# A change to a kernel

A Trainium2 kernel in Tile. Each change is traced through the code before it is run; then its result is given, and at the end why.

## The inputs

From the reference program:

~~~python
kernel_name = 'mk_xattn_ffn_d4_seqx_r4_9437e5'
~~~

The reference program's inputs, by name, type and shape:

~~~text
x: float32 [16, 256, 256]
ctx_1024: float32 [16, 256, 256]
mask_BxS2_ik0: int32 [16, 256]
L0_xattn_Wq: float32 [256, 256]
L0_xattn_Wk: float32 [256, 256]
L0_xattn_Wv: float32 [256, 256]
L0_ffn_Wg: float32 [8, 256]
L0_ffn_ln_scale: float32 [8, 256]
L0_ffn_ln_bias: float32 [8, 256]
L0_ffn_W1: float32 [8, 256, 64]
L0_ffn_b1: float32 [8, 64]
L0_ffn_W2: float32 [8, 64, 256]
L0_ffn_b2: float32 [8, 256]
L1_xattn_w_q: float32 [256, 256]
L1_xattn_w_kv: float32 [256, 512]
L1_xattn_w_proj: float32 [256, 256]
L1_xattn_b_proj: float32 [256]
L1_xattn_g_x: float32 [256]
L1_xattn_b_x: float32 [256]
L1_xattn_g_kv: float32 [256]
L1_xattn_b_kv: float32 [256]
L1_ffn_Wg: float32 [256, 16]
L1_ffn_W1: float32 [16, 256, 1024]
L1_ffn_A1: float32 [16, 256, 16]
L1_ffn_B1: float32 [16, 16, 1024]
L1_ffn_W2: float32 [16, 1024, 256]
L1_ffn_A2: float32 [16, 1024, 16]
L1_ffn_B2: float32 [16, 16, 256]
L2_xattn_Wq: float32 [256, 256]
L2_xattn_bq: float32 [256]
L2_xattn_Wk: float32 [256, 256]
L2_xattn_bk: float32 [256]
L2_xattn_Wv: float32 [256, 256]
L2_xattn_bv: float32 [256]
L2_xattn_Wo: float32 [256, 256]
L2_xattn_bo: float32 [256]
L2_ffn_ln1_w: float32 [256]
L2_ffn_c_attn_w: float32 [256, 768]
L2_ffn_c_proj_w: float32 [256, 256]
L2_ffn_ln2_w: float32 [256]
L2_ffn_router_w: float32 [256, 8]
L2_ffn_w1: float32 [256, 4096]
L2_ffn_w2: float32 [4096, 256]
L3_xattn_g1: float32 [256]
L3_xattn_b1: float32 [256]
L3_xattn_g2: float32 [256]
L3_xattn_b2: float32 [256]
L3_xattn_Wq: float32 [256, 512]
L3_xattn_Wkv: float32 [256, 1024]
L3_xattn_Wout: float32 [512, 256]
L3_xattn_bout: float32 [256]
L3_ffn_weight: float32 [256, 256]
L3_ffn_bias: float32 [256]
~~~

## The kernel

This version passes the check below. Parts that the changes do not touch are left out, as marked.

~~~python
from contextlib import ExitStack, contextmanager
import ml_dtypes
import numpy as np
import concourse.bass as bass
import concourse.tile as tile
from concourse import bass_isa, mybir
F32 = mybir.dt.float32
BF16 = mybir.dt.bfloat16
BF = ml_dtypes.bfloat16
I32 = mybir.dt.int32
U32 = mybir.dt.uint32
AF = mybir.ActivationFunctionType
# ... lines 13 to 16 left out
P = 128
B = 16
S = 256
D = 256
NI = S // P
NC = D // P
# ... lines 23 to 25 left out
MASK_FILL = -1e9
# ... lines 27 to 29 left out
def bcast(ap, axis, n):
    ap = ap.unsqueeze(axis)
    shape = list(ap.shape)
    shape[axis] = n
# ... lines 34 to 36 left out
class Stack:
    def __init__(self, ctx, tc, aps):
        self.ctx, self.tc, self.nc, self.a = ctx, tc, tc.nc, aps
        pool = lambda name, bufs, **kw: ctx.enter_context(tc.tile_pool(name=name, bufs=bufs, **kw))
        self.keep = pool("keep", 1)
        self.aw = pool("aw", 1)
        self.small = pool("small", 2)
        self.uid = 0
        self.dram = pool("dram", 1, space=bass.MemoryType.DRAM)
        self.x, self.ready, self.chores = [], None, []
        self.fetches, self.puts = [], []
        self.sides, self.ps_side = [], None
    def side(self, n=10**6, keep=0):
        for _ in range(min(n, len(self.sides) - keep)):
            self.sides.pop(0)()
    def side_sums(self):
        if self.ps_side is not None:
            return self.tile(self.ps_side, [P, 2, S], "side")
# ... lines 55 to 60 left out
    def psum(self, big, out, one):
        with ExitStack() as ctx:
            pool = lambda name, bufs: ctx.enter_context(
                self.tc.tile_pool(name=self.name(name), bufs=bufs, space=bass.MemoryType.PSUM)
# ... lines 65 to 67 left out
    def tile(self, pool, shape, tag, dtype=F32):
        return pool.tile(shape, dtype, tag=tag, name=self.name(tag))
    def constants(self):
# ... lines 71 to 85 left out
        self.vs = []
        for n in range(3):
            v = self.tile(self.keep, [P, NI, 16, 32], f"v{n}")
            nc.gpsimd.memset(v, 1.0)
            self.vs.append(v)
# ... lines 91 to 98 left out
    def loaded(self, key, shape, dtype=F32):
        t = self.tile(self.keep, shape, key, dtype)
        self.nc.scalar.dma_start(t, self.a[key])
        return t
    def load_rows(self, first, behind):
        nc = self.nc
        for b in range(first, behind):
            t = self.tile(self.keep, [P, NI, D], f"x{b}")
            nc.sync.dma_start(t, self.a["x"][b].rearrange("(i p) d -> p i d", p=P))
            self.x.append(t)
    def context(self, pool, b):
        t = self.tile(pool, [P, NI, D], "ctx")
        self.nc.sync.dma_start(t, self.a["ctx_1024"][b].rearrange("(i p) d -> p i d", p=P))
        return t
    def column(self, pool, key, n):
        t = self.tile(pool, [P, n], key)
        self.nc.sync.dma_start(t, self.a[key])
        return t
    def row(self, pool, key, n=D):
        t = self.tile(pool, [1, n], key)
        self.nc.sync.dma_start(t, self.a[key])
        return t
    def row_all(self, pool, key, n=D):
        t = self.tile(pool, [P, n], key)
        self.nc.sync.dma_start(t, self.a[key].partition_broadcast(P))
        return t
    def matrix(self, pool, src, tag, n):
        t = self.tile(pool, [P, src.shape[0] // P, n], tag)
        self.nc.sync.dma_start(t, src.rearrange("(c p) n -> p c n", p=P))
        return t
# ... lines 129 to 147 left out
    def centred(self, pool, src, mv, r, tag):
        t = self.tile(pool, [P, NI, D], tag)
# ... lines 150 to 156 left out
    def transposed(self, src, dst, scale=None, shift=None, ps=None):
        nc = self.nc
        if ps is None:
            ps = self.tile(self.ps_1, [P, NC, S], "ps1")
# ... lines 161 to 165 left out
        if scale is None:
            nc.scalar.copy(dst, ps)
            return
        for c in range(NC):
            nc.scalar.activation(
                dst[:, c, :], ps[:, c, :], AF.Identity,
                bias=0.0 if shift is None else shift[:, c : c + 1], scale=scale[:, c : c + 1],
            )
    PLANS = {
        "L0": (
            "pv3-1 r-2 turn_x+2 neg1+0",
            "q0+2 quotients1-1 r-2",
            "r-2 turn_c+2 pv0+0 load+4",
            "negT1+0 k0+2 q1+2",
            "pv1+0 r-2 x_stats+3",
            "turn_o-1 neg0+1 k1+2 v0+2 r-2",
            "pv2+0 x_norm+3 negT0+1",
            "quotients0+0 chores+0 v1+2 r-1",
        ),
        "L1": (
            "results+3 r-2 pv3-1",
            "results+3 quotients1-1 results+3 neg1+0 r-2 load+2 q0+2",
            "r-2 negT1+0",
            "q1+2 pv0+0",
            "x_stats+3 pv1+0 neg0+1",
            "turn_o-1 r-2 r-2 negT0+1",
            "pv2+0 p0-1 quotients0+0 x_norm+3",
            "p1-1 r-1 chores+0 turn_x+3",
        ),
        "L2": (
            "pv3-1 results+3 turn_x+2",
            "neg1+0 q+2 results+3 results+3",
            "negT1+0 x_stats+3 load+2 pv0+0",
            "quotients1-1",
            "pv1+0 x_norm+3 neg0+1",
# ... lines 201 to 204 left out
        "L2f": (
            "pv3-1 turn_x+2 r-2",
            "q0+2 r-2 quotients1-1 neg1+0 turn_c+2",
            "r-2 pv0+0",
            "negT1+0 k0+2 q1+2",
            "x_stats+3 pv1+0 k1+2 neg0+1 r-2",
            "turn_o-1 negT0+1 v0+2 r-2 quotients0+0",
            "inner-1 pv2+0 p0-1 x_norm+3",
            "p1-1 r-1 chores+0 v1+2",
        ),
    }
    def attention16(self, plan, *, after=None, **how):
        nc, tc = self.nc, self.tc
        self.how = how
        plan = [[(p[:-2], int(p[-2:])) for p in step.split()] for step in self.PLANS[plan]]
        with ExitStack() as ctx:
            pool = lambda name, bufs: ctx.enter_context(
                tc.tile_pool(name=self.name(name), bufs=bufs, reuse_waits="tile")
            )
            self.att1, self.att, self.att3 = pool("a1", 1), pool("a2", 2), pool("a3", 3)
            self.pTs, self.att6 = pool("a4", 4), pool("a6", 6)
            ctx.enter_context(self.psum(*how.get("banks", (2, 1, 3))))
            self.own, self.inner = how.get("own", False), how.get("inner", False)
            self.is_causal, self.masked = how.get("causal", False), how.get("masked", False)
# ... lines 229 to 234 stand in the diff
                if "rows" in how:
                    how["rows"]()
                self.ps_spare, self.v_free = (self.ps_big, "psb"), (2,)
                if self.ready:
# ... lines 239 to 245 stand in the diff
                        self.scores(at(it), at(it + 1), s)
                        self.side(1 if it < 0 else 10**6 if it < B - 1 else 0)
                        if later is not None and (it, s) == (B - 1, 1):
                            self.sides, self.v_free = later.pieces(), (1, 2)
                        if it >= B - 1 and self.sides:
                            self.side(1)
                        for piece, lag in plan[s]:
# ... lines 253 to 259 stand in the diff
                                if jobs:
                                    if at(it + 1):
                                        self.in_step(at(it + 1), s)
                                    jobs.pop(0)()
                    for go in self.fetches:
                        go()
                    self.fetches = []
                while self.puts:
                    self.puts.pop(0)()
        self.ready = None
    def in_step(self, wm, s):
        t, e, jj = s // 4, s // 2 % 2, s % 2
        self.nc.gpsimd.tensor_copy(self.spot, wm["max"][0:1, t, 0, 2 * (1 - jj), e, 0:1])
    def do_load(self, w):
        b, dma = w["b"], self.nc.sync.dma_start
        if self.ahead:
            w["k"] = self.tile(self.att3, [P, 2, S], "k")
            dma(w["k"], self.ahead.k[b])
            w["v"] = self.vs[b % 3]
            dma(w["v"], self.ahead.v[b])
            if self.masked:
                w["fill"] = self.tile(self.att3, [P, 2, S], "fill", BF16)
                dma(w["fill"], self.ahead.fill[b])
        elif not self.own and b > 1:
            w["ctx"] = self.context(self.att, b)
    def do_r(self, w):
        if self.after is not None:
            if "after" not in w:
                w["after"] = self.after(w["b"], w.get("inner", self.x[w["b"]]))
# ... lines 289 to 292 left out
                w["results"] = self.ready.combine(w["b"])
            for _ in range(3):
                next(w["results"], None)
    def do_x_stats(self, w):
        w["mv"] = self.mean_var(self.att6, self.x[w["b"]], "x")
        w["xr"] = self.rstd(self.att, w["mv"], "x", self.how.get("q_twice", False))
        if self.inner:
            w["r"] = self.rstd(self.att6, w["mv"], "y")
    def do_x_norm(self, w):
        xs, o_add = self.x[w["b"]], self.how.get("o_add")
        w["xn"] = self.centred(self.att, xs, w["mv"], w["xr"], "xn")
        if o_add is not None:
            self.nc.gpsimd.tensor_tensor(xs, xs, bcast(o_add, 1, NI), ALU.add)
    def do_turn_x(self, w):
        w["xT"] = self.tile(self.att1, [P, NC, S], "xT")
        self.transposed(w["xn"], w["xT"], self.how.get("q_scale"), self.how.get("q_shift"))
    def do_turn_c(self, w):
        w["cT"] = w["xT"]
        if not self.own:
            w["cT"] = self.tile(self.att1, [P, NC, S], "cT")
            self.transposed(w["ctx"], w["cT"])
    def do_q(self, w, t=None):
        if t is None:
# ... lines 316 to 322 stand in the diff
            return
        q, qo = self.tile(self.att3, [P, 2, S], "q"), self.tile(self.att3, [P, 2, S], "qo")
        w["q"] = q, qo
        if "q_add" in how:
            nc.vector.tensor_tensor(q, ps, bcast(how["q_add"], 2, S), ALU.add)
            nc.scalar.activation(qo, q, AF.Copy, scale=self.odd)
        elif how.get("relu"):
            nc.vector.tensor_scalar(q, ps, 0.0, None, ALU.max)
            nc.vector.tensor_scalar(qo, ps, 0.0, self.odd, ALU.max, ALU.mult)
        else:
            nc.vector.tensor_copy(q, ps)
            nc.scalar.activation(qo, ps, AF.Copy, scale=self.odd)
    def do_k(self, w, t):
        nc, how = self.nc, self.how
        ps = self.half(w, "psk", how["wk"], w["cT"], t)
        if t == 0:
            return
        k = w["k"] = self.tile(self.att3, [P, 2, S], "k")
        if how.get("relu"):
            nc.scalar.activation(k, ps, AF.Relu)
        else:
            nc.scalar.copy(k, ps)
    def half(self, w, key, m, src, t):
        if t == 0:
            w[key] = self.tile(self.ps_1, [P, 2, S], "ps1")
        for c in range(NC):
            self.nc.tensor.matmul(
                w[key][:, t, :], m[:, c, t * P : (t + 1) * P], src[:, c, :], start=c == 0, stop=c == NC - 1
            )
        return w[key]
    def half_of_rows(self, w, key, src, m, i):
        if i == 0:
            w[key] = self.tile(self.ps_1, [P, NI, D], "ps1")
        for c in range(NC):
            self.nc.tensor.matmul(
                w[key][:, i, :], src[:, c, i * P : (i + 1) * P], m[:, c, :], start=c == 0, stop=c == NC - 1
            )
        return w[key]
    def do_v(self, w, i):
        nc, how = self.nc, self.how
        ps = self.half_of_rows(w, "psv", w["cT"], how["wv"], i)
        if i == 0:
            return
        v = w["v"] = self.vs[w["b"] % 3]
        heads = lambda t: t.rearrange("p i (h d) -> p i h d", h=16)
        into, part = v[:, :, :, 0:16], heads(ps)
        if how.get("relu"):
            nc.scalar.activation(into, part, AF.Relu)
        else:
            nc.scalar.copy(into, part)
    def scores(self, we, wm, s):
        nc, causal, masked, scale = self.nc, self.is_causal, self.masked, self.how["scale"]
        t, e, jj = s // 4, s // 2 % 2, s % 2
        rows = lambda j: slice(32 * j, 32 * j + (32 if e else 16))
        group = lambda j: slice(32 * j, 32 * j + 32)
        if we:
            pe = self.tile(self.ps_big, [P, 2, NI, S], "psb")
        if wm:
            pm = self.tile(self.ps_big, [P, 2, NI, S], "psb")
        for i in range(NI):
            at = slice(i * P, (i + 1) * P)
            for u in range(2):
                if we:
                    j = 2 * jj + u
                    q, k = we["q"][e], we["k"]
                    lo = i * P if causal else 0
                    nc.tensor.matmul(
                        pe[:, u, i, lo:S], k[rows(j), t, at], q[rows(j), t, lo:S], start=True, stop=False
                    )
                if wm:
# ... lines 393 to 395 left out
                    nc.tensor.matmul(
                        pm[:, u, i, 0:hi], q[rows(j), t, at], k[rows(j), t, 0:hi], start=True,
                        stop=not (causal or masked),
                    )
                if we:
                    j = 2 * jj + u
                    sel = self.sel[:, e, :] if not masked else we["fill"][:, e, at]
# ... lines 403 to 411 left out
            if wm and causal:
                for g in range(4):
                    for u in range(2):
                        rows_of = group(2 * (1 - jj) + u)
                        nc.tensor.matmul(
                            pm[:, u, i, at], self.parts[rows_of, g], self.causal[rows_of, g], start=False, stop=g == 3
                        )
        if we:
            pT = self.tile(self.pTs, [P, 2, NI, S], "pT")
            we["pT", s] = pT
            if not causal:
                nc.scalar.activation(pT, pe, AF.Exp, scale=scale)
            else:
                for i in range(NI):
                    nc.scalar.activation(
                        pT[:, :, i, i * P : S], pe[:, :, i, i * P : S], AF.Exp, scale=scale
# ... lines 428 to 451 left out
    def do_negT(self, w, t):
        nc = self.nc
        ps = self.tile(self.ps_1, [P, S], "ps1", BF16)
        for i in range(NI):
            nc.tensor.transpose(ps[:, i * P : (i + 1) * P], self.negs[t][:, i, :], self.ident_b)
        negT = self.tile(self.att3, [P, S], f"negT{t}", BF16)
        nc.scalar.copy(negT, ps)
        w.setdefault("negT", {})[t] = negT
    def do_pv(self, w, g):
# ... lines 461 to 473 left out
        if e == 1:
            uT = self.tile(self.att1, [P, 2, S], "uT")
            nc.scalar.copy(uT, po)
            w["uT", t] = uT
    def do_quotients(self, w, t):
        nc = self.nc
        if t == 0:
            w["o"] = self.tile(self.att1, [P, NI, D], "o")
        ps = self.tile(self.ps_1, [P, NI, 2, P], "ps1")
# ... lines 483 to 490 left out
    def do_turn_o(self, w):
        if "wo" not in self.how:
            self.nc.vector.tensor_tensor(self.x[w["b"]], self.x[w["b"]], w["o"], ALU.add)
            return
        w["oT"] = self.tile(self.att1, [P, NC, S], "oT")
        self.transposed(w["o"], w["oT"])
    def do_inner(self, w):
        if self.inner:
            w["inner"] = self.centred(self.att, self.x[w["b"]], w["mv"], w["r"], "inner")
    def do_p(self, w, i=None):
        if i is None:
            self.do_p(w, 0)
            return self.do_p(w, 1)
        if "wo" not in self.how:
            return
        ps = self.half_of_rows(w, "pso", w["oT"], self.how["wo"], i)
        if i == 1:
            rows = w.get("inner", self.x[w["b"]])
            self.nc.vector.tensor_tensor(rows, ps, rows, ALU.add)
    def weights16(self, name, out=True):
        keys = ("wq", "wk", "wv") + (("wo",) if out else ())
        return {k: self.matrix(self.aw, self.a[name + k], k, D) for k in keys}
# ... lines 513 to 522 left out
    def attention64(self, *, after, **how):
        nc, tc = self.nc, self.tc
        self.how, self.after = how, after
        plan = [[(p[:-2], int(p[-2:])) for p in step.split()] for step in self.PLAN64]
        with ExitStack() as ctx:
            pool = lambda name, bufs, **kw: ctx.enter_context(
                tc.tile_pool(name=self.name(name), bufs=bufs, reuse_waits="tile", **kw)
# ... lines 530 to 533 left out
            with tc.manual_schedule(engines=ALL):
                work = [{"b": b, "P": {}, "PT": {}, "oT": None} for b in range(B)]
                at = lambda b: work[b] if 0 <= b < B else None
# ... lines 537 to 557 left out
    def load64(self, w, t):
        ahead, dma = self.how["ahead"], self.nc.sync.dma_start
# ... lines 560 to 582 left out
        w["xT"] = self.tile(self.att1, [P, NC, S], "xT")
        self.transposed(w["xn"], w["xT"], self.how["q_scale"], self.how["q_shift"])
    def half64(self, m, src, t):
        ps = self.tile(self.ps_1, [P, 2, S], "ps1")
# ... lines 587 to 610 left out
        p, pm = self.tile(self.pTs, [P, 2, NI, S], "P"), w.pop(("pm", t))
# ... lines 612 to 638 left out
        po = self.tile(self.ps_1, [P, S], "ps1")
# ... lines 640 to 646 left out
    def p64(self, w, i):
        nc, xs, wo = self.nc, self.x[w["b"]][:, i, :], self.how["wo"]
        ps = self.tile(self.ps_1, [P, D], "ps1")
# ... lines 650 to 653 left out
        return {k: self.tile(pool, [P, 4 if k == "wo" else NC, D if k == "wo" else HN * HD], k) for k in ("wq", "wk", "wv", "wo")}
    def loads64(self, w, name):
        return [
            lambda k=k: self.nc.sync.dma_start(w[k], self.a[name + k].rearrange("(c p) n -> p c n", p=P)) for k in w
        ]
    def layer0(self):
        nc, tc, a = self.nc, self.tc, self.a
        with ExitStack() as ctx:
            own = ctx.enter_context(tc.tile_pool(name="l0", bufs=1))
            w = self.weights16("L0_", out=False)
            r = Routed(self, own, e=8, k=1, run=8, hidden=64, gate="L0_wg", tag="L0")
            t = {}
            def weights(one):
# ... lines 667 to 669 left out
                for key in ("ls", "lb"):
                    t[key] = self.tile(one, [P, NC, 8], key)
                    nc.sync.dma_start(t[key], a["L0_" + key].rearrange("(c p) e -> p c e", p=P))
# ... lines 673 to 676 left out
            def scaled(one):
                both = self.tile(one, [P, 8, NC * 64 + 1], "w1b")
                nc.vector.memset(both, 0.0)
                for c in range(NC):
                    nc.vector.tensor_tensor(
                        both[:, :, c * 64 : (c + 1) * 64], t["w1"][:, c], bcast(t["ls"][:, c], 2, 64), ALU.mult
                    )
                ps = self.tile(self.ps_1, [64, 8], "ps1")
# ... lines 685 to 690 left out
                nc.vector.tensor_tensor(both[0:64, :, NC * 64], ps, t["b1"], ALU.add)
                nc.sync.dma_start(r.w1.rearrange("(e p) n -> p e n", p=P), both)
            def after(b, rows):
                mv = self.mean_var(self.att, rows, "i")
                rs = self.rstd(self.att, mv, "i", True)
                yield
                xn = self.centred(self.att, rows, mv, rs, "rn")
                yield
                yield from r.route(self.att, b, xn)
            self.begin1()
            with tc.tile_pool(name="l0w", bufs=1) as one:
                load = lambda first: lambda: self.load_rows(first, min(first + 4, B))
                clear, *zeros = r.clear(one)
                self.chores += [load(4), r.constants, clear, r.begin, lambda: weights(one), load(8)]
                self.chores += [load(12), self.load1, *zeros]
# ... lines 706 to 708 left out
                self.attention16("L0", relu=True, scale=0.25, after=after, later=self.ahead1, rows=lambda: self.load_rows(1, 4), **w)
            self.next_weights = {k: self.matrix(self.aw, a["L1_" + k], k, D) for k in ("wq", "wo")}
            with self.low_rank1():
                r.experts(AF.Gelu, head=(14, 10), each=1, keep=10, sides=True)
    def begin1(self):
        self.held1 = ExitStack()
        self.right = lambda name, bufs, held=self.held1: held.enter_context(
            self.tc.tile_pool(name=name, bufs=bufs, side="right")
        )
        one, a = self.right("l1a", 1), self.a
        w = {k: self.tile(one, [P, NC, D], k) for k in ("wk", "wv")}
        scale, shift = self.tile(one, [P, 2], "gkv"), self.tile(one, [P, 2], "bkv")
        def load1():
            for k in ("wk", "wv"):
                self.nc.sync.dma_start(w[k], a["L1_" + k].rearrange("(c p) n -> p c n", p=P))
            self.nc.sync.dma_start(scale, a["L1_gkv"])
            self.nc.sync.dma_start(shift, a["L1_bkv"])
        self.load1 = load1
        self.ahead1 = Ahead(self, self.right, "L1", **w, norm=True, scale=scale, shift=shift, masked=True)
    @contextmanager
    def low_rank1(self):
        nc, a = self.nc, self.a
        own = self.right("l1", 1)
        r = self.routed1 = Routed(self, own, e=16, k=4, run=4, hidden=1024, gate="L1_wg", tag="L1")
        with ExitStack() as held:
            lora = self.right("lora", 3, held)
            def load(e):
                def go():
                    nc.sync.dma_start(r.w2[:, e], a["L1_w2"][e].rearrange("(f p) d -> p f d", p=P))
                return go
            def low_rank(e, half):
                at = slice(half * 512, half * 512 + 512)
                t = {}
                def read():
# ... lines 743 to 745 left out
                    nc.sync.dma_start(t["w1"], a["L1_w1"][e, :, at].rearrange("(c p) f -> p c f", p=P))
# ... lines 747 to 771 left out
            pieces, self.sides = self.sides, []
            pieces.insert(6, r.begin)
            sums = [low_rank(e, half) for e in range(4) for half in range(2)]
            self.sides += [sums[0][0], sums[1][0]]
            for n, (_, first, second) in enumerate(sums):
                if n % 2 == 0:
                    self.sides.append(load(n // 2))
                self.sides += [*pieces[:2], *(read for read, *_ in sums[n + 2 : n + 3]), first, second]
                del pieces[:2]
            self.sides += pieces
            yield
    def layer1(self):
        r, w = self.routed1, self.next_weights
        with self.held1:
            self.held2 = ExitStack()
            pool = lambda name, bufs: self.held2.enter_context(self.tc.tile_pool(name=name, bufs=bufs))
            one = pool("l2x", 1)
            kv = {k: self.matrix(self.aw, self.a["L2_" + k], k, D) for k in ("wk", "wv")}
            self.ahead2 = Ahead(
                self, pool, "L2", **kv, k_add=self.column(one, "L2_bk", 2), v_add=self.row_all(one, "L2_bv")
            )
            with self.tc.tile_pool(name="l1x", bufs=1) as own:
                col = lambda key: self.column(own, key, 2)
                def after(b, rows):
                    mv = self.mean_var(self.att, rows, "i")
                    rs = self.rstd(self.att, mv, "i")
                    yield
                    xn = self.centred(self.att, rows, mv, rs, "rn")
                    yield
                    yield from r.route(self.att, b, xn)
                self.attention16(
                    "L1", scale=0.25, q_twice=True, q_scale=col("L1_gx"), q_shift=col("L1_bx"), masked=True,
                    o_add=self.row_all(own, "L1_bo"), after=after, ahead=self.ahead1, later=self.ahead2, **w,
# ... lines 805 to 823 stand in the diff
            )
            def load(e):
                def go():
                    at = slice(e * 512, e * 512 + 512)
                    nc.sync.dma_start(r.w2[:, e], a["L2f_w2"][at, :].rearrange("(f p) d -> p f d", p=P))
                return go
            self.chores += [r.constants, *(load(e) for e in range(3)), r.begin, *(load(e) for e in range(3, 8)), *loads]
            def after(b, rows):
                mv = self.mean_var(self.att, rows, "i")
                rs = self.rstd(self.att, mv, "i")
                yield
                xn = self.centred(self.att, rows, mv, rs, "rn")
# ... lines 836 to 852 stand in the diff
        with self.held3, self.tc.tile_pool(name="l3", bufs=1) as own:
            col = lambda key: self.column(own, key, 2)
            def after(b, rows):
                mv = self.mean_var(self.att, rows, "i")
                rs = self.rstd(self.att, mv, "i")
                yield
                xn = self.centred(self.att, rows, mv, rs, "rn")
                yield
                xnT = self.xnT[:, b]
                self.transposed(xn, xnT)
                yield
                nc.vector.tensor_reduce(
                    self.x_maxes[:, b : b + 1], xnT, AX.XY, ALU.max, apply_absolute_value=True
                )
                yield
            self.attention64(
                after=after, scale=0.125, q_scale=col("L3_g1"), q_shift=col("L3_b1"),
                o_add=self.row_all(own, "L3_bo"), ahead=self.ahead3, **w,
            )
    def fp8_scale(self, pool, sums, amax, tag):
        nc = self.nc
        row = self.tile(sums, [P, 2, S], "ps1")[0:1, 0, 0:P]
        nc.tensor.transpose(row, amax, self.ident)
# ... lines 876 to 882 left out
    def fp8_rounded(self, pool, src, s, s20, dst, n):
        nc = self.nc
        t, big = self.tile(pool, [P, NC, n], "t8"), self.tile(pool, [P, NC, n], "big8")
        nc.scalar.activation(big, src, AF.Copy, scale=s20)
        nc.scalar.activation(t, src, AF.Copy, scale=s)
# ... lines 888 to 892 left out
    def layer3(self, out, w):
        nc, tc = self.nc, self.tc
        with ExitStack() as ctx:
            pool = lambda name, bufs: ctx.enter_context(tc.tile_pool(name=name, bufs=bufs, reuse_waits="tile"))
            one = pool("q1", 1)
            self.xnT, self.x_maxes = self.tile(one, [P, B, NC, S], "xnT"), self.tile(one, [P, B], "x_maxes")
            wt, bias = self.tile(one, [P, NC, D], "w"), self.tile(one, [3, D], "bias")
# ... lines 900 to 902 left out
            wq = self.tile(one, [P, NC, D], "wq8", BF16)
            def scaled(sums, values, tag):
                n = values.shape[-1]
                ps = self.tile(sums, [P, 2, S], "ps1")[:, 0, 0:n]
                nc.tensor.matmul(ps, self.ones, values, start=True, stop=True)
                all_ = self.tile(one, [P, n], tag + "all")
# ... lines 909 to 911 left out
            def load():
                nc.sync.dma_start(wt, self.a["L3_w"].rearrange("(c p) n -> p c n", p=P))
            def rounded():
                w_max = self.tile(one, [P, 1], "w_max")
                nc.vector.tensor_reduce(w_max, wt, AX.XY, ALU.max, apply_absolute_value=True)
                s, inv = self.fp8_scale(one, self.ps_1, w_max, "w")
                both = self.tile(one, [1, 2], "wboth")
                nc.vector.tensor_copy(both[:, 0:1], s)
                nc.vector.tensor_scalar(both[:, 1:2], s, 2.0 ** 20, None, ALU.mult)
                both = scaled(self.ps_1, both, "w")
                self.fp8_rounded(one, wt, both[:, 0:1], both[:, 1:2], wq, D)
                scales.append((both, inv))
            self.chores += [load, lambda: None, rounded]
            self.layer3_attention(w)
            two = pool("q2", 2)
            space = dict(space=bass.MemoryType.PSUM)
            sums, ps_1 = (ctx.enter_context(tc.tile_pool(name=n, bufs=b, **space)) for n, b in (("pss", 2), ("psq", 4)))
            with tc.manual_schedule(engines=ALL):
# ... lines 930 to 939 left out
                bias3 = self.tile(one, [3, D], "bias3", BF16)
                for n in range(3):
                    part = self.tile(one, [3, D], f"part{n}", BF16)
# ... lines 943 to 945 left out
                    at = self.ident[0:3, n : n + 1]
                    if n == 0:
                        nc.vector.tensor_scalar(bias3, part, at, None, ALU.mult)
                    else:
                        nc.vector.scalar_tensor_tensor(bias3, part, at, bias3, ALU.mult, ALU.add)
                def first(b):
                    xq = self.tile(two, [P, NC, S], "xq8", BF16)
                    self.fp8_rounded(two, self.xnT[:, b], three[:, 0:1], three[:, 1:2], xq, S)
                    return xq
                xq = first(0)
                for b in range(B):
                    ps = self.tile(ps_1, [P, NI, D], "psq")
                    for i in range(NI):
                        nc.tensor.matmul(ps[:, i, :], ones3, bias3, start=True, stop=False)
                        for c in range(NC):
                            nc.tensor.matmul(
                                ps[:, i, :], xq[:, c, i * P : (i + 1) * P], wq[:, c, :], start=False, stop=c == NC - 1
                            )
                    if b + 1 < B:
                        xq = first(b + 1)
                    o = self.tile(two, [P, NI, D], "o16", BF16)
                    nc.scalar.activation(o, ps, AF.Copy, scale=three[:, 2:3])
                    nc.vector.tensor_tensor(self.x[b], self.x[b], o, ALU.add)
                    nc.sync.dma_start(out[b].rearrange("(i p) d -> p i d", p=P), self.x[b])
    def run(self, out):
        self.load_rows(0, 1)
        self.constants()
        self.sent = self.tile(self.dram, [8 * Routed.region, D], "sent")
# ... lines 974 to 984 stand in the diff
        self.one, self.two, self.four = (pool(what, n) for what, n in (("ahead1", 1), ("ahead2", 2), ("ahead4", 4 if norm else 3)))
        self.lead = 4 if norm else 3
        self.wk, self.wv = wk, wv
        self.norm, self.scale, self.shift, self.k_add, self.v_add, self.masked = norm, scale, shift, k_add, v_add, masked
        self.nk = wk.shape[-1] // P
        dram = lambda shape, what, dtype=F32: [s.tile(s.dram, shape, f"{name}{what}{b}", dtype) for b in range(B)]
        self.k = dram([P, self.nk, S], "k")
        self.v = dram([P, NI, 16, 32] if self.nk == 2 else [P, NI, HN * HD], "v")
        if masked:
            self.fill = dram([P, 2, S], "fill", BF16)
    def pieces(self):
        work, calls = [{"b": b} for b in range(B)], []
        def go(*jobs):
            jobs = [(f, work[b], *more) for f, b, *more in jobs if 0 <= b < B]
            if jobs:
                calls.append(lambda: [f(w, *more) for f, w, *more in jobs])
        for b in range(-4, B):
            go((self.load, b + self.lead), (self.turn, b + 1))
            for h in range(self.nk // 2):
                go(*([(self.stats, b + 3)] if h == 0 else []), (self.keys, b, h))
            if self.nk == 2:
                go((self.norms, b + 2), (self.values, b))
            else:
                for i in range(NI):
                    go(*([(self.norms, b + 2)] if i == 0 else []), (self.values64, b, i))
        return calls
    def load(self, w):
        s = self.s
        w["ctx"] = s.context(self.four, w["b"])
        if self.masked:
            w["raw"] = self.mask(w["b"])
    def stats(self, w):
        if self.norm:
            w["mv"] = self.s.mean_var(self.four, w["ctx"], "c")
            w["r"] = self.s.rstd(self.four, w["mv"], "c")
    def norms(self, w):
        if self.norm:
# ... lines 1022 to 1034 left out
    def fills(self):
        s, raws, calls = self.s, {}, []
        for b in range(B):
            def load(b=b):
                raws[b] = self.mask(b)
# ... lines 1040 to 1046 left out
            calls += [load, make]
        return [calls[0], *(lambda c=calls[n : n + 2]: [f() for f in reversed(c)] for n in range(1, 2 * B - 1, 2)), calls[-1]]
    def turn(self, w):
        w["cT"] = self.s.tile(self.two, [P, NC, S], "cT")
        self.s.transposed(w["ctx"], w["cT"], self.scale, self.shift, self.s.side_sums())
    def keys(self, w, h):
        s, nc = self.s, self.s.nc
        if h == 0:
            w["k"] = s.tile(self.two, [P, self.nk, S], "k")
        k = w["k"][:, 2 * h : 2 * h + 2, :]
        ps = s.side_sums()
        for t in range(2):
            for c in range(NC):
                nc.tensor.matmul(
                    ps[:, t, :], self.wk[:, c, (2 * h + t) * P : (2 * h + t + 1) * P], w["cT"][:, c, :],
# ... lines 1062 to 1065 left out
        elif self.k_add is not None:
# ... lines 1067 to 1072 left out
    def values(self, w):
        s, nc = self.s, self.s.nc
        ps = s.side_sums()
        for i in range(NI):
            for c in range(NC):
                nc.tensor.matmul(
                    ps[:, i, :], w["cT"][:, c, i * P : (i + 1) * P], self.wv[:, c, :], start=c == 0, stop=c == NC - 1
                )
        v = s.vs[s.v_free[w["b"] % len(s.v_free)]]
        heads = lambda t: t.rearrange("p i (h d) -> p i h d", h=16)
        into, part = v[:, :, :, 0:16], heads(ps)
        if self.v_add is not None:
# ... lines 1085 to 1087 left out
        (nc.scalar if self.v_add is None else nc.sync).dma_start(self.v[w["b"]], v)
    def values64(self, w, i):
        s, nc = self.s, self.s.nc
        v = w["v"] = w.get("v", s.vs[s.v_free[w["b"] % len(s.v_free)]].rearrange("p i h d -> p i (h d)"))
        ps = s.side_sums().rearrange("p u n -> p (u n)")
        for c in range(NC):
            nc.tensor.matmul(ps, w["cT"][:, c, i * P : (i + 1) * P], self.wv[:, c, :], start=c == 0, stop=c == NC - 1)
# ... lines 1095 to 1097 left out
class Routed:
    rows = B * S
    region = rows + P
    most = 132
    def __init__(self, stack, pool, *, e, k, run, hidden, gate, tag, scale=None, w1=None):
        self.s, self.nc = stack, stack.nc
        self.e, self.k, self.run, self.hidden, self.scale = e, k, run, hidden, scale
        s, nc = stack, self.nc
        self.by_choice = run == e
        self.slots = k if self.by_choice else run
        self.asked = 2 if self.by_choice else 1
        self.tiles = self.rows * k * run // e // P + (run - 1 if self.by_choice else 0)
        self.all_tiles = self.tiles if self.by_choice else self.rows * min(k, run) // P + run - 1
        tile = lambda shape, name, dtype=F32: s.tile(pool, shape, name, dtype)
        keep = lambda shape, name, dtype=F32: s.tile(s.keep, shape, name + tag, dtype)
        self.small = hidden == 64
        self.nf = max(hidden // P, 1)
        self.groups, self.wide = max(hidden // 512, 1), min(hidden, 512)
        cols = NC * self.wide + self.small
        self.w1 = s.tile(s.dram, [run * self.groups * P, cols], "rw1" + tag) if w1 is None else w1
        if self.small:
            self.w2 = tile([hidden + 1, run, D], "rw2")
        else:
            self.w2 = tile([P, run, self.nf, D], "rw2")
        self.wg = tile([P, NC, e], "rwg")
        self.c, self.todo = {}, [(self.wg, s.a[gate].rearrange("(c p) e -> p c e", p=P))]
        def load(key, shape, dtype=F32, part=None):
            t = self.c[key] = tile(shape, key, dtype)
            src = s.a[f"{key}_{tag}"] if f"{key}_{tag}" in s.a else s.a[key]
            self.todo.append((t, src if part is None else src[:, 0:part]))
        load("c_below", [P, run, run])
        load("c_upto", [P, run, run])
        load("c_before", [P, P], BF16)
        load("c_ones_b", [P, P], BF16)
        load("c_jk", [P, 2])
        load("c_p", [P, 1])
        load("c_base", [P, run], part=run)
        self.next = tile([P, run], "next")
        n = self.rows // P
        self.pos = tile([P, n, self.slots], "pos")
        self.chosen = tile([P, n, self.slots, run if self.by_choice else 1], "chosen")
        self.gates = keep([P, n, self.slots], "gates")
        self.index = keep([P, n, self.slots], "index", I32)
        self.sent = s.sent
        self.results = s.results[0 : self.all_tiles * P, :]
        self.group, self.scatters = "scatters" + tag, []
        self.bound = run * self.region - 1
# ... lines 1145 to 1160 left out
        s, nc, e, k, run, slots, c = self.s, self.nc, self.e, self.k, self.run, self.slots, self.c
        tile = lambda shape, tag, dtype=F32: s.tile(pool, shape, tag, dtype)
        tt, ts, reduce = nc.vector.tensor_tensor, nc.vector.tensor_scalar, nc.vector.tensor_reduce
        xT = s.tile(s.att1, [P, NC, S], "rT")
        s.transposed(xn, xT, self.scale)
        yield
        lg = s.tile(s.ps_1, [P, NI, e], "ps1")
# ... lines 1168 to 1176 left out
        some = lg[:, :, 0:run]
# ... lines 1178 to 1197 left out
        ps = s.tile(s.ps_1, [P, 3, run], "ps1")
# ... lines 1199 to 1271 left out
        expert, before, most = tile("expert"), tile("before"), tile("most")
# ... lines 1273 to 1287 left out
    def indices(self, pool, rows, n, end):
# ... lines 1289 to 1291 left out
        shift, edge, more = tile([P, run], "shift"), tile([P, run], "edge"), tile([P, run], "more")
# ... lines 1293 to 1303 left out
        nr, slots = self.rows // P, self.slots
        if self.by_choice:
# ... lines 1306 to 1311 left out
            shift = of(shift, "of_shift")
# ... lines 1313 to 1315 left out
            more = of(more, "of_more")
            yield
            index = self.index.rearrange("p n k -> p (n k)")
        else:
            pos, index = self.pos, self.index
            shift, edge, more = bcast(shift, 1, nr), bcast(edge, 1, nr), bcast(more, 1, nr)
        at = tile(list(pos.shape), "at")
# ... lines 1323 to 1329 left out
    def experts(self, func, head=(0, 0), each=0, keep=0, sides=False):
# ... lines 1331 to 1340 left out
        with ExitStack() as ctx:
            pool = lambda name, bufs, **kw: ctx.enter_context(tc.tile_pool(name=s.name(name), bufs=bufs, **kw))
            one, two, four, eight = pool("r1", 1), pool("r2", 2), pool("r4", 4), pool("r8", 8)
            space = dict(space=bass.MemoryType.PSUM)
            w1s = pool("rw", 8 if self.small else 3 * self.groups)
            ps, ps1 = pool("rps", 2, **space), pool("rps1", 1 if sides else 2, **space)
# ... lines 1347 to 1351 left out
            done = s.tile(one, [P, run], "done")
            nc.vector.tensor_scalar(done, end, self.c["c_p"], None, ALU.is_le)
            first, expert = self.table(one, "p", done, [P, 1], self.c["c_p"], n, last, step)
            both = s.tile(one, [P, 3], "both")
# ... lines 1356 to 1371 left out
            def registers(t):
                if t % 8 == 0:
                    at = slice(t, min(t + 8, P))
# ... lines 1375 to 1388 left out
            def load(start):
                x = s.tile(eight, [P, D], "ex")
                go = nc.sync.dma_start(x, self.sent[bass.ds(start, P), :]).ins
                for put in self.scatters:
                    tc.add_manual_dep(go, put.name, DATA, reason="rows of any scatter")
                return x
# ... lines 1395 to 1410 left out
            def hiddens(t, ws, xT):
# ... lines 1412 to 1421 left out
                for g, w in enumerate(ws):
                    ph = s.tile(ps, [P, 4, P], "psh")
                    for f in range(4):
                        for c in range(NC):
                            at = c * self.wide + f * P
# ... lines 1427 to 1443 left out
            early, many = 6, self.tiles
# ... lines 1445 to 1479 left out
            more = nc.values_load(total, max_val=self.all_tiles, **limits)
            with tc.If(more > many):
# ... lines 1482 to 1484 left out
                done = s.tile(one, [1, left, run], "rdone")
# ... lines 1486 to 1491 left out
                with tc.For_i(0, left, 1) as t:
                    start = nc.values_load(late[:, 0, bass.ds(t, 1)], engines=[eng.SP], max_val=far, **limits)
                    place = nc.values_load(late[:, 1, bass.ds(t, 1)], engines=[eng.PE], max_val=most, **limits)
                    at = nc.values_load(late[:, 2, bass.ds(t, 1)], engines=[eng.SP], max_val=w1_most, **limits)
# ... lines 1496 to 1531 left out
def laid_out(i):
# ... lines 1533 to 1542 left out
    fill, col = 4.0 * MASK_FILL, np.zeros(P, np.float32)
# ... lines 1544 to 1548 left out
    above = np.arange(P)[None, :] > np.arange(P)[:, None]
# ... lines 1550 to 1573 left out
    for h in range(2):
        for n in range(2):
            at = slice(512 * h + 256 * n, 512 * h + 256 * n + 256)
# ... lines 1577 to 1612 left out
~~~

## The check

Each version is built for the chip and then run in the instruction-level simulator with its race detector on. The run must end, and the outputs must be finite and agree with the reference within bounds. A version can fail by a data race, a semaphore race, a deadlock, NaN or inf, wrong values, a read of memory that it has not written, or a refusal by the build. The simulator fills memory that was never written with NaN and refuses most reads of bytes that still belong to an earlier tile. Tile gives a tile its slot at its first write; tiles of one tag take their slots in the order in which the code first writes them, while other ready work may be reordered; a deadlock over slots is found when the kernel is built.

## Change 1, to the kernel above

~~~diff
--- before.py
+++ after.py
@@ -229,6 +229,10 @@
             self.after, self.ahead, later = after, how.get("ahead"), how.get("later")
             with tc.manual_schedule(engines=ALL):
                 work = [{"b": b} for b in range(B)]
+                early = how.get("early")
+                if early is not None:
+                    early.rest()
+                    work[: len(early.work)] = early.work
                 if not (self.own or self.ahead):
                     for b in range(2):
                         work[b]["ctx"] = self.context(self.att, b)
@@ -239,7 +243,7 @@
                     self.ready.standing(self.att1)
                 at = lambda b: work[b] if 0 <= b < B else None
                 lags = [lag for step in plan for _, lag in step]
-                for it in range(-max(lags), B - min(lags)):
+                for it in range(-1 if early else -max(lags), B - min(lags)):
                     if self.ready and self.ready.asked <= it + 4 < B:
                         self.fetches += self.ready.fetched(it + 4)
                     for s in range(8):
@@ -253,7 +257,7 @@
                             if piece == "chores":
                                 for _ in range(min(3, len(self.chores)) if it >= 0 else 0):
                                     self.chores.pop(0)()
-                            elif at(it + lag):
+                            elif at(it + lag) and piece not in at(it + lag).get("done", ()):
                                 getattr(self, "do_" + piece.rstrip("0123"))(at(it + lag), *map(int, piece[len(piece.rstrip("0123")):]))
                         if at(it + 1) or at(it - 2):
                             for jobs in [self.fetches or self.puts] + ([self.puts] if s in (1, 3) else []):
@@ -316,7 +320,7 @@
             self.do_q(w, 0)
             return self.do_q(w, 1)
         nc, how = self.nc, self.how
-        if t == 0:
+        if t == 0 and "done" not in w:
             w["max"] = self.tile(self.att, [P, 2, NI, 4, 2, 3], "max")
         ps = self.half(w, "psq", how["wq"], w["xT"], t)
         if t == 0:
@@ -805,19 +809,35 @@
                 )
             w = self.next_weights = {k: self.matrix(self.aw, self.a["L2_" + k], k, D) for k in ("wq", "wo")}
             r.experts(AF.Gelu_apprx_tanh, head=(8, 4), sides=True)
-    def layer2_attention(self):
+    def begin3(self, w3):
+        self.held3 = ExitStack()
+        pool = lambda name, bufs: self.held3.enter_context(self.tc.tile_pool(name=name, bufs=bufs, side="right"))
+        one = pool("l3x", 1)
+        col = lambda key: self.column(one, key, 2)
+        self.ahead3 = Ahead(
+            self, pool, "L3", wk=w3["wk"], wv=w3["wv"], norm=True, scale=col("L3_g2"), shift=col("L3_b2"),
+        )
+    def early_ffn(self, held):
+        pool = lambda name, bufs: held.enter_context(self.tc.tile_pool(name=name, bufs=bufs, side="right"))
+        ln1 = self.tile(pool("early", 1), [P, 2], "L2f_ln1")
+        def load():
+            self.nc.sync.dma_start(ln1, self.a["L2f_ln1"])
+            return {k: self.matrix(self.aw, self.a["L2f_" + k], k, D) for k in ("wq", "wk", "wv")}
+        return Early(self, pool, load, dict(q_twice=True, q_scale=ln1))
+    def layer2_attention(self, early):
         w = self.next_weights
         with self.held2, self.tc.tile_pool(name="l2a", bufs=1) as own:
             self.attention16(
                 "L2", scale=0.25, q_add=self.column(own, "L2_bq", 2), o_add=self.row_all(own, "L2_bo"),
-                ahead=self.ahead2, banks=(3, 1, 1), **w,
+                ahead=self.ahead2, later=early, banks=(3, 1, 1), **w,
             )
-    def layer2_ffn(self, loads, w3):
+    def layer2_ffn(self, loads, early, held):
         nc, tc, a = self.nc, self.tc, self.a
         with ExitStack() as ctx:
             own = ctx.enter_context(tc.tile_pool(name="l2", bufs=1))
-            w = self.weights16("L2f_")
-            ln1 = self.column(own, "L2f_ln1", 2)
+            w = {k: early.how[k] for k in ("wq", "wk", "wv")}
+            w["wo"] = self.matrix(self.aw, a["L2f_wo"], "wo", D)
+            ln1 = early.how["q_scale"]
             r = Routed(
                 self, own, e=8, k=2, run=8, hidden=512, gate="L2f_wg", tag="L2", scale=self.column(own, "L2f_ln2", 2),
                 w1=a["L2f_w1"],
@@ -836,17 +856,11 @@
                 nc.gpsimd.tensor_tensor(self.x[b], self.x[b], rows, ALU.add)
                 yield
                 yield from r.route(self.att, b, xn)
-            self.held3 = ExitStack()
-            pool = lambda name, bufs: self.held3.enter_context(self.tc.tile_pool(name=name, bufs=bufs, side="right"))
-            one = pool("l3x", 1)
-            col = lambda key: self.column(one, key, 2)
-            self.ahead3 = Ahead(
-                self, pool, "L3", wk=w3["wk"], wv=w3["wv"], norm=True, scale=col("L3_g2"), shift=col("L3_b2"),
-            )
             self.attention16(
                 "L2f", own=True, causal=True, scale=0.25, q_twice=True, q_scale=ln1, inner=True, after=after,
-                later=self.ahead3, **w
+                later=self.ahead3, early=early, **w
             )
+            held.close()
             r.experts(AF.Gelu, head=(12, 7), each=1, keep=24, sides=True)
     def layer3_attention(self, w):
         nc, a = self.nc, self.a
@@ -974,11 +988,53 @@
         self.results = self.tile(self.dram, [Routed.most * P, D], "results")
         self.layer0()
         self.layer1()
-        self.layer2_attention()
-        with self.tc.tile_pool(name="l3w", bufs=1) as pool:
+        with self.tc.tile_pool(name="l3w", bufs=1, side="right") as pool:
             w = self.weights64(pool)
-            self.layer2_ffn(self.loads64(w, "L3_"), w)
+            self.begin3(w)
+            with ExitStack() as held:
+                early = self.early_ffn(held)
+                self.layer2_attention(early)
+                self.layer2_ffn(self.loads64(w, "L3_"), early, held)
             self.layer3(out, w)
+class Early:
+    done = ("x_stats", "x_norm", "turn_x", "turn_c", "q0", "q1", "k0", "k1", "v0", "v1", "load")
+    def __init__(self, stack, pool, load, how):
+        self.s, self.load, self.how = stack, load, dict(how)
+        self.two = pool("early2", 2)
+        self.work = [{"b": b, "done": self.done} for b in range(2)]
+    def tile(self, shape, dtype, tag, name):
+        s = self.s
+        if tag == "ps1":
+            return s.tile(s.ps_big, [P, 2, NI, S], "psb")[:, 0]
+        return self.att.tile(shape, dtype, tag=tag, name=name)
+    def within(self, jobs):
+        s = self.s
+        kept = {k: getattr(s, k) for k in ("how", "own", "inner", "att", "att1", "att3", "att6", "ps_1")}
+        self.att = s.att
+        s.how, s.own, s.inner = self.how, True, True
+        s.att3 = s.att6 = self.two
+        s.att = s.ps_1 = self
+        for f, *more in jobs:
+            f(*more)
+        for k, v in kept.items():
+            setattr(s, k, v)
+    def pieces(self):
+        s = self.s
+        self.how.update(self.load())
+        calls = []
+        for w in self.work:
+            both = lambda f, w=w: [(f, w, 0), (f, w, 1)]
+            calls += [[(s.do_x_stats, w)], [(s.do_x_norm, w)], [(s.do_turn_x, w), (s.do_turn_c, w)], both(s.do_q), both(s.do_k)]
+            if w["b"] == 1:
+                calls += [both(s.do_v)]
+        return [lambda jobs=jobs: self.within(jobs) for jobs in calls]
+    def rest(self):
+        s = self.s
+        s.side()
+        for w in self.work:
+            w["max"] = s.tile(s.att, [P, 2, NI, 4, 2, 3], "max")
+        for i in range(NI):
+            s.do_v(self.work[0], i)
 class Ahead:
     def __init__(self, stack, pool, name, *, wk, wv, norm=False, scale=None, shift=None, k_add=None, v_add=None, masked=False):
         s = self.s = stack
~~~

### Trace

**Step 1. The diff, hunk by hunk.**
- `attention16` start: `early.rest()` runs once L2f's pools exist, then `work[0:2]` becomes `early.work`.
- Loop range: with `early`, `it` starts at -1.
- Piece dispatch: pieces named in `done` are skipped.
- `do_q`: no `max` tile when `"done"` is in `w`.
- `begin3`: pools of `Ahead` L3 are opened earlier, on the right side.
- `early_ffn`: `ln1`, and a `load` that puts `wq`, `wk`, `wv` in `aw`.
- `layer2_attention`: `later=early`. `layer2_ffn`: weights come from `early.how`, and `held.close()` follows the attention.
- `run`: `l3w` goes on the right, opened before L2 attention.
- `class Early`: `two = pool("early2", 2)`, `work`, `tile`, `within`, `pieces`, `rest`.

**Step 2. Do all pieces run before L2's attention ends?** `pieces()` gives 5 calls for batch 0 and 6 for batch 1, 11 in all. They are installed at `(it, s) == (B - 1, 1)`, so at (15, 1). Lag -1 in plan L2 (`pv3-1`) makes the range reach at least `it` = 16. `if it >= B - 1 and self.sides: self.side(1)` pops one per step: 7 at `it` = 15 (s = 1..7) and 8 at `it` = 16, which is 15 chances. All 11 run inside L2's attention, the last at (16, 3), so `s.side()` in `rest` finds nothing. This part closes.

**Step 3. Weights and `ln1`.** `self.how.update(self.load())` writes `wq`, `wk`, `wv` into `aw`, which has one slot per tag. L2's `wq` is last read by `q+2` at `it` = 13. `wk` and `wv` for L2 belong to `ahead2`, whose sides drain while `it < B - 1` at the latest, and L2 attention reads k and v from DRAM. All earlier readers precede the writes. `ln1` gets its DMA in the same `load`, ahead of `do_turn_x`. These names have a writer before the first read.

**Step 4. PSUM.** Under `within`, `s.ps_1 = self`, and `Early.tile` with tag `ps1` returns `s.tile(s.ps_big, [P, 2, NI, S], "psb")[:, 0]`. A `psb` tile is 2·2·256·4 = 4096 bytes, two banks. `[:, 0]` is [P, 2, 256], one bank. With `banks=(3, 1, 1)` that is 6 banks of `psb`, plus one each, 8 in all. `both(s.do_q)` runs t = 0 and 1 in one call, so each borrowed tile is filled and read before the next is asked for. No shape or bank fault shows.

**Step 5. Tiles from `att3` and `att6`.** Both names point at `self.two`, two slots per tag. Two batches write `q`, `qo`, `k`, the statistics and `r` once each. They live until `held.close()`, after L2f's attention, so `do_inner` can still read `mv` and `r`. `xr` and `xn` come from `self.att`, which is L2's two-slot pool, and are read only by `do_x_norm` and `do_turn_x` in the pieces. This closes.

**Step 6. Where does `xT` go?** `do_turn_x` has `w["xT"] = self.tile(self.att1, [P, NC, S], "xT")`. `within` saves `att1` in `kept`, but its assignments are `s.att3 = s.att6 = self.two` and `s.att = s.ps_1 = self`. `att1` is not reassigned, so it remains L2's own `pool("a1", 1)` with one slot for `xT`. With `s.own = True`, `do_turn_c` sets `w["cT"] = w["xT"]`, the same tile.

**Step 7. Who reads batch 0's `xT`, and when?** In order:
- (15, 3), call 3: batch 0's `xT` is written.
- Calls 4 and 5: `do_q` and `do_k` of batch 0 read it.
- Call 8, at (16, 0): batch 1's `do_turn_x` makes a second `xT` tile in the same one-slot pool and writes it.
- Calls 9 to 11: q, k and v of batch 1 read the second tile.
- After L2's `ExitStack` closes, in L2f's attention: `rest` runs `s.do_v(self.work[0], i)`, and `half_of_rows(w, "psv", w["cT"], how["wv"], i)` reads batch 0's `xT`.

Only batch 1 has `both(s.do_v)` in its calls. Batch 0's V is deferred because `self.vs[0]` is also batch 15's (15 % 3 = 0), and `pv3-1` reads it at `it` = 16.

**Step 8. What happens to the slot?** Does anything free it between call 3 and call 8? A tile's release depends on all of its accessors, and the four matmuls of `do_v` in `rest` are accessors of the first `xT`. The first write of the second `xT` (the scaled activation in `transposed`) needs that one slot. So that write waits for the release, and the release waits for matmuls that stand later in the code. `manual_schedule(engines=ALL)` sets ScalarE's and TensorE's orders only inside each attention's own region, so it does not put L2's matmuls ahead of `rest`'s; the PSUM pools do. Batch 1's q matmuls read the second `xT` and write a borrowed `psb` tile of L2's `ps_big`; `rest`'s matmuls write a tile of L2f's `ps_1`, which lies partly on the banks of that closed pool and by default waits for all of its users, so TensorE cannot run the matmuls that would free the slot. The cycle is closed: the write waits for the release, the release for `do_v` of batch 0, and `do_v` for TensorE work that needs the write.

**Step 9. Could it be something milder?** The tile is also read after its pool closed, and L2f's pools would want that space. If the slot were handed over regardless, V of batch 0 would come from another tile's bytes. Since release follows accessors, the slot is not handed over, and the slot deadlock comes first. It is certain on every schedule.

**Step 10. Loop start.** At `it` = -1, `x_stats+3` and `x_norm+3` serve batch 2, and `turn_x+2` at `it` = 0 turns it. Batches 0 and 1 skip. `max` for both is taken in `rest` from L2f's `att`, two slots, before batch 2's at `it` = 0, in the same order as before.

**Step 11. Pools on the right side.** `l3w`, then `held3`, then `held` open in that order, and `held.close()` comes before `held3` closes. Nesting holds. The space total cannot be formed, since allocation lines of `Ahead` and others are left out.

**Step 12. Weighing.** The one firm fault is the single `xT` slot of L2's `a1`, asked for by batch 1 while batch 0's tile has a reader in `rest`. The forecast is a deadlock over slots, found at the build. A refusal or a stale read through the closed pool is the less likely label.

Verdict before the run: it deadlocks (chance of passing: 4 in 100).

### Result

The version deadlocked.

~~~text
DeadlockException: Deadlock detected!
Tile wo_4494_21216 (needed by I-21217, InstDMACopy from kernel.py::127) is waiting for a slot of tag 'wo' of pool 'aw' (bufs=1); all of that tag's slots are held by wo_3142_14247.
Tile xT_4476_21138 (needed by I-21144, InstActivation from kernel.py::170) is waiting for a slot of tag 'xT' of pool 'a1_3576' (bufs=1); all of that tag's slots are held by xT_4441_21004.
If the tiles on a line above must be live at the same time, raise bufs= for their tag or give some of them another tag.
  line 1665, in kernel: with tile.TileContext(nc) as tc, ExitStack() as ctx:
~~~

## Trying a fix

Step 8 already found this fault: `xT_4476`, batch 1's, waits for the one slot of `a1_3576` held by `xT_4441`, batch 0's, which `rest` still reads. The wait of `wo_4494` on `wo_3142` likely follows, since batch 15's output projection stands behind the blocked matmuls.

~~~diff
--- before.py
+++ after.py
@@ -1013,5 +1013,5 @@
         self.att = s.att
         s.how, s.own, s.inner = self.how, True, True
-        s.att3 = s.att6 = self.two
+        s.att1 = s.att3 = s.att6 = self.two
         s.att = s.ps_1 = self
         for f, *more in jobs:
~~~

Both early `xT` tiles now get a slot each in `early2`, which stays open until `held.close()`, so batch 1's write waits for nothing in `rest`. `within` already saves and restores `att1`. The price is two slots of 2 KiB per partition on the right side; the space total rests on left-out lines and is the main risk, next to a fault that the deadlock hid in the borrowed PSUM tiles or in the early start. Chance of passing: 83 in 100.

The patched version was refused by the build.

~~~text
ValueError: Not enough space for pool "a4_4513" with 16 kb per partition, max_allocated=0 in MemoryType.SB. There was 13.125 kb per partition left
  Pool allocated at kernel.py:221
  line 1665, in kernel: with tile.TileContext(nc) as tc, ExitStack() as ctx:
~~~

### A second try, on top of the first

The slot deadlock is not reported this time. The first patch fell short on space: two `xT` tiles of 2·256·4 = 2048 bytes per partition added 4 KiB to `early2`, still open when line 221 opens L2f's `a4_4513`. Four `pT` slots need 16 kb and 13.125 are left. One extra slot would still leave only 15.125, so batch 0's `xT` must not be kept for `rest` at all. Its V can be made sooner: the last reader of `vs[0]` is batch 15's `pv3-1` at (16, 0). A call at (16, 1) therefore writes V after it in program order, and before batch 1's `turn_x` asks for the one slot of L2's `a1`. Seven calls precede (16, 0), so one empty call fills that step. `rest` then needs no `do_v`, and `att1` goes back to L2's pool.

~~~diff
--- before.py
+++ after.py
@@ -1013,5 +1013,5 @@
         self.att = s.att
         s.how, s.own, s.inner = self.how, True, True
-        s.att1 = s.att3 = s.att6 = self.two
+        s.att3 = s.att6 = self.two
         s.att = s.ps_1 = self
         for f, *more in jobs:
@@ -1025,5 +1025,8 @@
         for w in self.work:
             both = lambda f, w=w: [(f, w, 0), (f, w, 1)]
-            calls += [[(s.do_x_stats, w)], [(s.do_x_norm, w)], [(s.do_turn_x, w), (s.do_turn_c, w)], both(s.do_q), both(s.do_k)]
+            calls += [[(s.do_x_stats, w)], [(s.do_x_norm, w)]]
+            if w["b"] == 1:
+                calls += [[], both(s.do_v, self.work[0])]
+            calls += [[(s.do_turn_x, w), (s.do_turn_c, w)], both(s.do_q), both(s.do_k)]
             if w["b"] == 1:
                 calls += [both(s.do_v)]
@@ -1034,6 +1037,4 @@
         for w in self.work:
             w["max"] = s.tile(s.att, [P, 2, NI, 4, 2, 3], "max")
-        for i in range(NI):
-            s.do_v(self.work[0], i)
 class Ahead:
     def __init__(self, stack, pool, name, *, wk, wv, norm=False, scale=None, shift=None, k_add=None, v_add=None, masked=False):
~~~

There are now 13 calls for 15 chances, the last at (16, 5). V of batch 0 comes ninth, at (16, 1), and batch 1's `turn_x` tenth, so every reader of the first `xT` precedes the second write. Taking 4 KiB back leaves 17.125 kb for the 16 of `a4`, and 1.125 for `a6`. That pool's small tiles stand in left-out lines, and they are the main risk, before any value fault still hidden. Chance of passing: 73 in 100.

The patched version passed the check.

The pass confirms the order (turn, q, k and V of batch 0, then batch 1's `turn_x`) and that the space suffices; the patched version was not run on a chip. The patch cures the fault and keeps the early work, at one empty step tied to the call count. "must not be kept for `rest` at all" overstates: only extra slots without space freed elsewhere are ruled out. `pv3-1` as last reader rests partly on left-out lines.

## Why change 1 failed

A tile's slot is released only after all its accessors. Before the change each batch's V stood before the next batch's turn, so one `xT` slot was enough. The first patch met a second rule: all SBUF pools open at once share one space, and slots added to one are missing for the next.

On a chip. The build stops while the instructions are being ordered, so no program exists and nothing reaches a chip.

The trace in hindsight. The forecast of a deadlock was right. Steps 6 to 8 decided it. Recounted for the failing version: 5 + 6 = 11 calls for 15 chances, call 3 at (15, 3), call 8 at (16, 0), call 11 at (16, 3), and 6 + 1 + 1 = 8 banks. Step 3 did not look at `wo`, which the message also lists; its wait is likely a consequence, since the patched version loads `wo` the same way and passes. Step 2's bound on the range uses only the printed lags of plan L2, part of which is left out; a lower lag there would only add chances. Step 11 left the space total open, and the first try fell there by its own two added slots. The patched version's 13 calls end at (16, 5), and its pass settles the space for the check.

To carry over. When work of a next phase is hoisted into an earlier one and one piece of it is postponed, list every tile that piece reads, find the pool each came from, and check that the slots of its tag suffice: no later tile may need a slot that only the postponed reader can free, while that reader has to wait, through a fixed engine order, its data or the banks of a closed pool, for work that needs the later tile. Before adding slots as the cure, see whether the reader can move ahead of the next request, since space may be short.
